# A change to a kernel

A Trainium2 kernel in Tile. Each change is traced through the code before it is run; then its result is given, and at the end why.

## The inputs

From the reference program:

~~~python
kernel_name = 'mk_flamingo_gated_d1_seqx_r8_77eb4d'
~~~

The reference program's inputs, by name, type and shape:

~~~text
x: float32 [8, 256, 128]
ctx_1024: float32 [8, 256, 128]
g_xattn: float32 [1]
g_ffn: float32 [1]
L0_xattn_Wq: float32 [128, 128]
L0_xattn_bq: float32 [128]
L0_xattn_Wk: float32 [128, 128]
L0_xattn_bk: float32 [128]
L0_xattn_Wv: float32 [128, 128]
L0_xattn_bv: float32 [128]
L0_xattn_Wo: float32 [128, 128]
L0_xattn_bo: float32 [128]
L0_ffn_Wqkv: float32 [6, 128, 3072]
L0_ffn_q_scale: float32 [6, 64]
L0_ffn_k_scale: float32 [6, 64]
L0_ffn_Wo: float32 [6, 1024, 128]
L0_ffn_ln_g: float32 [6, 128]
L0_ffn_ln_b: float32 [6, 128]
L0_ffn_W1: float32 [6, 128, 682]
L0_ffn_b1: float32 [6, 682]
L0_ffn_W2: float32 [6, 341, 128]
L0_ffn_b2: float32 [6, 128]
~~~

## The kernel

This version passes the check below. Parts that the changes do not touch are left out, as marked.

~~~python
from contextlib import ExitStack
import numpy as np
import concourse.bass as bass
import concourse.tile as tile
from concourse import mybir
from concourse.masks import make_identity
from concourse._compat import with_exitstack
F32 = mybir.dt.float32
BF16 = mybir.dt.bfloat16
I32 = mybir.dt.int32
AF = mybir.ActivationFunctionType
ALU = mybir.AluOpType
AX = mybir.AxisListType
PSUM = bass.MemoryType.PSUM
P = 128
B, T, D = 8, 256, 128
NT = T // P
XH, XD = 16, 8
DEPTH, HEADS, DH, WIN = 6, 16, 64, 32
INNER = HEADS * DH
NPAIR = HEADS // 2
FF = int(D * 4 * 2 / 3)
FCH = [(0, 128), (128, 128), (256, FF - 256)]
EPS = 1e-5
MASKED = -1e30
@with_exitstack
def tile_gated_block(ctx: ExitStack, tc: tile.TileContext, a: dict, out: bass.AP):
    nc = tc.nc
    const = ctx.enter_context(tc.tile_pool(name="const", bufs=1))
    state = ctx.enter_context(tc.tile_pool(name="state", bufs=1))
    wpool = ctx.enter_context(tc.tile_pool(name="weights", bufs=2))
    small = ctx.enter_context(tc.tile_pool(name="small", bufs=4))
    ident = const.tile([P, P], F32, name="ident")
    make_identity(nc, ident)
    ident_b = const.tile([P, P], BF16, name="ident_b")
    nc.vector.tensor_copy(ident_b, ident)
    half_neg = const.tile([P, 4], F32, name="half_neg")
    nc.gpsimd.memset(half_neg, -0.5)
    gate = {}
    for n in ("g_xattn", "g_ffn"):
        raw = const.tile([P, 1], F32, name=f"raw_{n}")
        nc.gpsimd.dma_start(raw, a[n].partition_broadcast(P))
        gate[n] = const.tile([P, 1], F32, name=f"tanh_{n}")
        nc.scalar.activation(gate[n], raw, AF.Tanh)
    def load_const(name, shape, src, dtype=F32):
        t = const.tile(shape, dtype, name=name)
        nc.gpsimd.dma_start(t, src)
        return t
    rope = {
        n: load_const(n, [P, NT, DH], a[n].rearrange("(t p) d -> p t d", p=P))
        for n in ("c_cos_q", "c_sin_q", "c_cos_k", "c_sin_k")
    }
    mask = load_const("mask", [P, WIN + P], a["c_mask"], BF16)
    mask_own = const.tile([P, 4, P], BF16, name="mask_own")
    mask_ext = const.tile([P, 3, WIN + P], BF16, name="mask_ext")
    for i in range(4):
        nc.vector.tensor_copy(mask_own[:, i, :], mask[:, WIN:])
    for i in range(3):
        nc.vector.tensor_copy(mask_ext[:, i, :], mask)
    qk_scale = {
        n: load_const(n, [P, DEPTH, DH], a[f"L0_ffn_{n}"].partition_broadcast(P))
        for n in ("q_scale", "k_scale")
    }
    with nc.allow_non_contiguous_dma(reason="small vectors onto partitions"):
        ln_g = load_const("ln_g", [P, DEPTH], a["L0_ffn_ln_g"].rearrange("l p -> p l"))
        ln_b = load_const("ln_b", [P, DEPTH], a["L0_ffn_ln_b"].rearrange("l p -> p l"))
        b2 = load_const("b2", [P, DEPTH], a["L0_ffn_b2"].rearrange("l p -> p l"))
        b1 = const.tile([P, 2, 3, DEPTH], F32, name="b1")
        for s in range(2):
            for c, (o, n) in enumerate(FCH):
                nc.gpsimd.dma_start(
                    b1[:n, s, c, :],
                    a["L0_ffn_b1"][:, s * FF + o : s * FF + o + n].rearrange("l p -> p l"),
                )
    x1 = [state.tile([P, NT, D], F32, name=f"x1_{b}") for b in range(B)]
# ... lines 76 to 94 stand in the diff
        for i, s in enumerate(srcs):
            stats = small.tile([P, 6], F32, tag="stats", name="stats")
            nc.vector.bn_stats(stats, s)
            nc.vector.bn_aggr(mv[:, i, :], stats)
        rstd = small.tile([P, n], F32, tag=f"rstd{tag}", name="rstd")
        nc.vector.tensor_scalar(rstd, mv[:, :, 1], EPS, None, ALU.add)
        nc.gpsimd.tensor_tensor(rstd, rstd, half_neg[:, :n], ALU.pow)
        for i, s in enumerate(srcs):
            nc.vector.tensor_scalar(
                dst[:, i, :], s, mv[:, i, 0:1], rstd[:, i : i + 1], ALU.subtract, ALU.mult
            )
    def load_layer(l):
        w = {}
        w["qkv"] = wpool.tile([P, 3 * INNER], F32, tag="qkv", name="w_qkv")
        for i in range(3):
            nc.sync.dma_start(
                w["qkv"][:, i * INNER : (i + 1) * INNER],
                a["L0_ffn_Wqkv"][l][:, i * INNER : (i + 1) * INNER],
            )
        w["o"] = wpool.tile([P, NPAIR, D], F32, tag="o", name="w_o")
        nc.sync.dma_start(w["o"], a["L0_ffn_Wo"][l].rearrange("(c p) d -> p c d", p=P))
        w["1"] = wpool.tile([P, 2 * FF], F32, tag="w1", name="w_1")
        nc.sync.dma_start(w["1"], a["L0_ffn_W1"][l])
        w["2"] = wpool.tile([P, 3, D], F32, tag="w2", name="w_2")
        for c, (o, n) in enumerate(FCH):
            nc.sync.dma_start(w["2"][:n, c, :], a["L0_ffn_W2"][l][o : o + n, :])
        for s in ("q", "k"):
            sc = qk_scale[f"{s}_scale"][:, l : l + 1, :]
            for n in ("cos", "sin"):
                w[n + s] = wpool.tile([P, NT, DH], F32, tag=n + s, name=n + s)
            nc.gpsimd.tensor_tensor(
                w["cos" + s], rope[f"c_cos_{s}"], sc.to_broadcast([P, NT, DH]), ALU.mult
            )
            for lo, hi in ((0, 32), (32, 0)):
                nc.gpsimd.tensor_tensor(
                    w["sin" + s][:, :, lo : lo + 32],
                    rope[f"c_sin_{s}"][:, :, lo : lo + 32],
                    sc[:, :, hi : hi + 32].to_broadcast([P, NT, 32]),
                    ALU.mult,
                )
        return w
    with ExitStack() as c1:
        xc = c1.enter_context(tc.tile_pool(name="x_const", bufs=1))
        io = c1.enter_context(tc.tile_pool(name="x_io", bufs=2))
        wk = c1.enter_context(tc.tile_pool(name="x_work", bufs=2))
        pp = c1.enter_context(tc.tile_pool(name="x_probs", bufs=10))
        ps_s = c1.enter_context(tc.tile_pool(name="x_ps_s", bufs=2, space=PSUM))
        ps_o = c1.enter_context(tc.tile_pool(name="x_ps_o", bufs=2, space=PSUM))
        ps_m = c1.enter_context(tc.tile_pool(name="x_ps_m", bufs=2, space=PSUM))
        w_nat = {}
        for n in ("Wq", "Wk", "Wv", "Wo"):
            w_nat[n] = xc.tile([P, D], F32, name=f"nat_{n}")
            nc.sync.dma_start(w_nat[n], a[f"L0_xattn_{n}"])
        bias_pad = {}
        for n in ("bq", "bk"):
            bias_pad[n] = xc.tile([P, 4], F32, name=f"pad_{n}")
            nc.vector.memset(bias_pad[n], 0.0)
            src = a[f"L0_xattn_{n}"].rearrange("(g j i) -> j i g", j=4, i=XD)
            for j in range(4):
                nc.gpsimd.dma_start(bias_pad[n][32 * j : 32 * j + XD, :], src[j])
        row8 = xc.tile([1, 4], F32, name="row8")
        nc.vector.memset(row8, 1.0)
        for j in range(4):
            nc.sync.dma_start(bias_pad["bk"][32 * j + XD : 32 * j + XD + 1, :], row8)
        bias_row = {}
        for n in ("bv", "bo"):
            bias_row[n] = xc.tile([P, D], F32, name=f"row_{n}")
            nc.gpsimd.dma_start(bias_row[n], a[f"L0_xattn_{n}"].partition_broadcast(P))
        w_t = {}
        for n in ("Wq", "Wk", "Wv", "Wo"):
            pt = ps_m.tile([P, D], F32, tag="m", name="pw")
            nc.tensor.transpose(pt, w_nat[n], ident)
            if n in ("Wq", "Wk"):
                w_t[n] = xc.tile([P, 4, 4, 32], F32, name=f"t_{n}")
                nc.vector.memset(w_t[n], 0.0)
                nc.vector.tensor_copy(
                    w_t[n][:, :, :, 0:XD], pt.rearrange("p (g j i) -> p g j i", g=4, j=4)
                )
            else:
                w_t[n] = xc.tile([P, D], F32, name=f"t_{n}")
                nc.vector.tensor_copy(w_t[n], pt)
        v_aug, nmaxp = [], []
        for i in range(2):
            v_aug.append(xc.tile([P, NT, XH, 32], F32, name=f"v_aug{i}"))
            nc.vector.memset(v_aug[i], 0.0)
            nc.vector.memset(v_aug[i][:, :, :, XD : XD + 1], 1.0)
            nmaxp.append(xc.tile([P, NT, 4, 4, 32], F32, name=f"nmaxp{i}"))
            nc.gpsimd.memset(nmaxp[i], 0.0)
        def cross(b):
            xin = io.tile([P, NT, D], F32, tag="xin", name="xin")
            cin = io.tile([P, NT, D], F32, tag="cin", name="cin")
            nc.sync.dma_start(xin, a["x"][b].rearrange("(t p) d -> p t d", p=P))
            nc.sync.dma_start(cin, a["ctx_1024"][b].rearrange("(t p) d -> p t d", p=P))
            y = wk.tile([P, NT, D], F32, tag="y", name="y")
            layer_norm(y, [xin[:, t, :] for t in range(NT)], "x")
            act_t = {}
            for n, src in (("y", y), ("c", cin)):
                pt = ps_m.tile([P, T], F32, tag="m", name="pt")
                for t in range(NT):
                    nc.tensor.transpose(pt[:, t * P : (t + 1) * P], src[:, t, :], ident)
                act_t[n] = wk.tile([P, T], F32, tag=f"{n}T", name=f"{n}T")
                nc.scalar.copy(act_t[n], pt)
            qT = wk.tile([P, 4, T], F32, tag="qT", name="qT")
            kT = wk.tile([P, 4, T], F32, tag="kT", name="kT")
            for g2 in range(2):
                for dst, wn, src, bias in (
                    (qT, "Wq", "y", "bq"),
                    (kT, "Wk", "c", "bk"),
                ):
                    pm = ps_m.tile([P, 2, T], F32, tag="m", name="pm")
                    for i in range(2):
                        g = 2 * g2 + i
                        nc.tensor.matmul(
                            pm[:, i, :],
# ... lines 209 to 213 left out
                    for i in range(2):
                        g = 2 * g2 + i
                        if dst is qT:
                            nc.vector.tensor_scalar(
                                qT[:, g, :], pm[:, i, :], bias_pad[bias][:, g : g + 1],
                                XD ** -0.5, ALU.add, ALU.mult,
                            )
                        else:
                            nc.vector.tensor_scalar(
                                kT[:, g, :], pm[:, i, :], bias_pad[bias][:, g : g + 1],
                                None, ALU.add,
                            )
            v = v_aug[b % 2]
            pm = ps_m.tile([P, NT, D], F32, tag="m", name="pv")
            for t in range(NT):
                nc.tensor.matmul(
                    pm[:, t, :], act_t["c"][:, t * P : (t + 1) * P], w_t["Wv"],
                    start=True, stop=True,
                )
            for t in range(NT):
                nc.vector.tensor_tensor(
                    v[:, t, :, :XD], pm[:, t, :].rearrange("p (h d) -> p h d", d=XD),
                    bias_row["bv"].rearrange("p (h d) -> p h d", d=XD), ALU.add,
                )
            nmax = nmaxp[b % 2]
            for t in range(NT):
                for g0 in (0, 2):
                    for j0 in (0, 2):
                        pss = ps_s.tile([P, 2, 2, T], F32, tag="s", name="pss")
                        for i in range(2):
                            for jj in range(2):
                                r0 = 32 * (j0 + jj)
                                nc.tensor.matmul(
                                    pss[:, jj, i, :],
                                    qT[r0 : r0 + 32, g0 + i, t * P : (t + 1) * P],
                                    kT[r0 : r0 + 32, g0 + i, :],
                                    start=True, stop=True,
                                )
                        nc.vector.tensor_reduce(
                            nmax[:, t, g0 : g0 + 2, j0 : j0 + 2, XD : XD + 1].rearrange(
                                "p g j o -> p j g o"
                            ),
                            pss, AX.X, ALU.max, negate=True,
                        )
                pn = ps_m.tile([P, 4, P], F32, tag="m", name="pn")
                for g in range(4):
                    nc.tensor.transpose(
                        pn[:, g, :], nmax[:, t, g].rearrange("p j i -> p (j i)"), ident
                    )
                q = qT[:, :, t * P : (t + 1) * P]
                nc.vector.tensor_tensor(q, pn, q, ALU.add)
            yield
            oT = wk.tile([P, 4, T], F32, tag="oT4", name="oT4")
            for g0 in (0, 2):
                prT = {}
                for kt in range(NT):
                    for j0 in (0, 2):
                        pss = ps_s.tile([P, 2, 2, T], F32, tag="s", name="pssT")
                        for i in range(2):
                            for jj in range(2):
                                r0 = 32 * (j0 + jj)
                                nc.tensor.matmul(
                                    pss[:, jj, i, :],
                                    kT[r0 : r0 + 32, g0 + i, kt * P : (kt + 1) * P],
                                    qT[r0 : r0 + 32, g0 + i, :],
                                    start=True, stop=True,
                                )
                        pr = pp.tile([P, 2, 2, T], F32, tag="pr", name="prT")
                        nc.scalar.activation(pr, pss, AF.Exp)
                        prT[kt, j0] = pr
                po = ps_o.tile([P, 2, T], F32, tag="o", name="po")
                for i in range(2):
                    for kt in range(NT):
                        for j in range(4):
                            nc.tensor.matmul(
                                po[32 * j : 32 * (j + 1), i, :],
                                v[:, kt, 4 * (g0 + i) + j, :],
                                prT[kt, j - j % 2][:, j % 2, i, :],
                                start=(kt == 0), stop=(kt == NT - 1),
                            )
                nc.scalar.copy(oT[:, g0 : g0 + 2, :], po)
            y2 = wk.tile([P, NT, D], F32, tag="y2", name="y2")
            for t in range(NT):
                po = ps_m.tile([P, XH, 32], F32, tag="m", name="pon")
                for g in range(4):
                    nc.tensor.transpose(
                        po[:, 4 * g : 4 * (g + 1), :].rearrange("p h i -> p (h i)"),
                        oT[:, g, t * P : (t + 1) * P], ident,
                    )
                rs = small.tile([P, XH, 1], F32, tag="x_rs", name="rs")
                nc.vector.reciprocal(rs, po[:, :, XD : XD + 1])
                o = wk.tile([P, XH, XD], F32, tag="o", name="o")
                nc.vector.tensor_tensor(
                    o, po[:, :, :XD], rs.to_broadcast([P, XH, XD]), ALU.mult
                )
                pt = ps_m.tile([P, P], F32, tag="m", name="pot")
                nc.tensor.transpose(pt, o.rearrange("p h d -> p (h d)"), ident)
                oTt = wk.tile([P, P], F32, tag="oT", name="oT")
                nc.scalar.copy(oTt, pt)
                pm = ps_m.tile([P, D], F32, tag="m", name="pout")
                nc.tensor.matmul(pm, oTt, w_t["Wo"], start=True, stop=True)
                att = wk.tile([P, D], F32, tag="att", name="att")
                nc.vector.tensor_tensor(att, pm, bias_row["bo"], ALU.add)
                nc.vector.scalar_tensor_tensor(
                    x1[b][:, t, :], att, gate["g_xattn"], xin[:, t, :], ALU.mult, ALU.add
                )
            layer_norm(y2, [x1[b][:, t, :] for t in range(NT)], "x")
            pt = ps_m.tile([P, T], F32, tag="m", name="pst")
            for t in range(NT):
                nc.tensor.transpose(pt[:, t * P : (t + 1) * P], y2[:, t, :], ident)
            nc.vector.tensor_copy(st[b][0:64, 0:T], pt[0:64, :])
            nc.vector.tensor_copy(st[b][64:128, 1 : T + 1], pt[64:128, :])
            yield
        seqs = [cross(b) for b in range(B)]
        for b in range(B + 1):
            if b < B:
                next(seqs[b])
            if b == 0:
                w = load_layer(0)
            if b > 0:
                next(seqs[b - 1])
    wk = ctx.enter_context(tc.tile_pool(name="work", bufs=2))
    tmp = ctx.enter_context(tc.tile_pool(name="tmp", bufs=2))
    pp = ctx.enter_context(tc.tile_pool(name="probs", bufs=3))
    ps_p = ctx.enter_context(tc.tile_pool(name="ps_p", bufs=2, space=PSUM))
    ps_s = ctx.enter_context(tc.tile_pool(name="ps_s", bufs=2, space=PSUM))
    ps_m = ctx.enter_context(tc.tile_pool(name="ps_m", bufs=2, space=PSUM))
# ... lines 341 to 346 stand in the diff
            if bias is None:
                nc.vector.tensor_tensor(s, pm[lo : lo + 64, :], s, ALU.add)
            else:
# ... lines 350 to 495 stand in the diff
                    for par in range(2):
                        h = 2 * pair + par
                        o = po[par * DH : (par + 1) * DH, c, :]
                        nc.tensor.matmul(
                            o[:, P:] if kt else o[:, : P + WIN],
                            v[:, kt, h * DH : (h + 1) * DH],
# ... lines 502 to 562 stand in the diff
            pt = ps_m.tile([P, NT, 64], F32, tag="m", name="pres")
            for t in range(NT):
                nc.tensor.transpose(
                    pt[:, t, :],
                    st[b][lo : lo + 64, t * P + c : (t + 1) * P + c],
                    ident[lo : lo + 64, lo : lo + 64],
                )
            nc.vector.scalar_tensor_tensor(
                res[:, :, lo : lo + 64], pt, gate["g_ffn"], x1[b][:, :, lo : lo + 64],
                ALU.mult, ALU.add,
            )
        nc.sync.dma_start(out[b].rearrange("(t p) d -> p t d", p=P), res)
def _constants():
    f = np.float32
    half = np.arange(0, DH, 2, dtype=f)
    inv_freq = f(1.0) / f(10000.0) ** (half / f(DH))
    t = np.arange(T, dtype=f)
    freqs = t[:, None] * inv_freq[None, :]
    freqs = np.concatenate([freqs, freqs], -1)
    base = (half + f(0.4 * DH)) / f(1.4 * DH)
    power = (t - f(T // 2)) / f(WIN // 2)
    scale = base[None, :] ** power[:, None]
    scale = np.concatenate([scale, scale], -1)
    cos, sin = np.cos(freqs), np.sin(freqs)
    sin = np.concatenate([-sin[:, : DH // 2], sin[:, DH // 2 :]], -1)
    qk = f(8.0)
    i, j = np.arange(P)[:, None], np.arange(P + WIN)[None, :] - WIN
    win = i // WIN * WIN
    seen = (j <= i) & (j >= i - WIN) & (j >= win - WIN)
    mask = np.where(seen, f(0.0), f(MASKED)).astype(mybir.dt.np(BF16))
    return {
        "c_cos_q": (cos * scale * qk).astype(f),
        "c_sin_q": (sin * scale * qk).astype(f),
        "c_cos_k": (cos / scale).astype(f),
        "c_sin_k": (sin / scale).astype(f),
        "c_mask": mask,
    }
def kernel(**inputs):
    import concourse.bacc as bacc
    from concourse.bass_utils import run_bass_kernel_spmd
    arrays = {n: np.ascontiguousarray(v) for n, v in inputs.items()}
    arrays.update(_constants())
    nc = bacc.Bacc("TRN2", target_bir_lowering=False, num_devices=1)
    aps = {
        n: nc.dram_tensor(f"in_{n}", v.shape, mybir.dt.from_np(v.dtype), kind="ExternalInput").ap()
        for n, v in arrays.items()
    }
    out = nc.dram_tensor("out", (B, T, D), F32, kind="ExternalOutput").ap()
    with tile.TileContext(nc) as tc:
        tile_gated_block(tc, aps, out)
    r = run_bass_kernel_spmd(nc, [{f"in_{n}": v for n, v in arrays.items()}], core_ids=[0])
    return r.results[0]["out"]
~~~

## The check

Each version is built for the chip and then run in the instruction-level simulator with its race detector on. The run must end, and the outputs must be finite and agree with the reference within bounds. A version can fail by a data race, a semaphore race, a deadlock, NaN or inf, wrong values, a read of memory that it has not written, or a refusal by the build. The simulator fills memory that was never written with NaN and refuses most reads of bytes that still belong to an earlier tile. Tile gives a tile its slot at its first write; tiles of one tag take their slots in the order in which the code first writes them, while other ready work may be reordered; a deadlock over slots is found when the kernel is built.

## Change 1, to the kernel above

~~~diff
--- before.py
+++ after.py
@@ -76,19 +76,6 @@
     st = [state.tile([P, T + 1], F32, name=f"st_{b}") for b in range(B)]
     for b in range(B):
         nc.gpsimd.memset(st[b][64:, 0:1], 0.0)
-    def inverse_sqrt(x, least):
-        x = x.rearrange("p i h -> p (i h)")
-        y = small.tile([P, 2 * HEADS], F32, tag="rn", name="rn")
-        t = small.tile([P, 2 * HEADS], F32, tag="rn_t", name="rn_t")
-        nc.vector.tensor_scalar(x, x, least, None, ALU.max)
-        yi = y.bitcast(I32)
-        nc.vector.tensor_scalar(yi, x.bitcast(I32), 1, None, ALU.logical_shift_right)
-        nc.vector.tensor_scalar(yi, yi, -1.0, float(0x5F3759DF), ALU.mult, ALU.add)
-        for _ in range(3):
-            nc.vector.tensor_tensor(t, x, y, ALU.mult)
-            nc.vector.scalar_tensor_tensor(t, t, -0.5, y, ALU.mult, ALU.mult)
-            nc.vector.scalar_tensor_tensor(y, t, 1.5, y, ALU.add, ALU.mult)
-        return y.rearrange("p (i h) -> p i h", i=2)
     def layer_norm(dst, srcs, tag):
         n = len(srcs)
         mv = small.tile([P, n, 2], F32, tag=f"mv{tag}", name="mv")
@@ -341,6 +328,20 @@
     prT0 = state.tile([P, HEADS, P + WIN], F32, name="prT0")
     prT1 = state.tile([P, HEADS, P], F32, name="prT1")
     nc.gpsimd.memset(prT0[: P - WIN, :, P:], 0.0)
+    GROUPS = [(0, 0, 4), (0, 4, 4), (1, 0, 3), (1, 3, 3), (1, 6, 2)]
+    def columns(t):
+        return {
+            2 * (g0 + i) + par: 2 * g0 + par * n + i
+            for gt, g0, n in GROUPS
+            if gt == t
+            for par in range(2)
+            for i in range(n)
+        }
+    col0, col1 = columns(0), columns(1)
+    SLOTS = 5
+    pieces = []
+    def at(k, time, fn, *args):
+        pieces.append((k * SLOTS + time, len(pieces), fn, args))
     def add_to_stream(b, pm, bias=None):
         for lo, c in ((0, 0), (64, 1)):
             s = st[b][lo : lo + 64, c : c + T]
@@ -350,146 +351,179 @@
                 nc.vector.scalar_tensor_tensor(
                     s, pm[lo : lo + 64, :], bias[lo : lo + 64, :], s, ALU.add, ALU.add
                 )
-    def project(b, t, w, qT, kT, v):
-        xs = st[b][:, t * P : (t + 1) * P]
-        ss = small.tile([P, 2, HEADS], F32, tag="ss", name="ss")
-        rot = []
-        for i, s in enumerate(("q", "k")):
-            sq = tmp.tile([P, HEADS, DH], F32, tag="sq", name="sq", bufs=1)
-            u = tmp.tile([P, HEADS, DH], F32, tag="u", name="u", bufs=3)
-            r = tmp.tile([P, HEADS, DH], F32, tag="r", name="r")
-            for c in range(2):
-                o = i * INNER + c * 512
-                hs = slice(c * 8, (c + 1) * 8)
-                pj = ps_p.tile([P, 8, DH], F32, tag="pj", name="pj")
-                nc.tensor.matmul(pj, xs, w["qkv"][:, o : o + 512], start=True, stop=True)
-                nc.scalar.activation(sq[:, hs, :], pj, AF.Square)
-                nc.vector.tensor_tensor(
-                    u[:, hs, :], pj, w["cos" + s][:, t : t + 1, :].to_broadcast([P, 8, DH]),
-                    ALU.mult,
-                )
-                swapped = pj.rearrange("p h (two d) -> p h two d", two=2)[:, :, ::-1, :]
-                nc.vector.tensor_tensor(
-                    r[:, hs, :].rearrange("p h (two d) -> p h two d", two=2), swapped,
-                    w["sin" + s][:, t : t + 1, :]
-                    .rearrange("p o (two d) -> p o two d", two=2)
-                    .to_broadcast([P, 8, 2, DH // 2]),
-                    ALU.mult,
-                )
-            nc.vector.tensor_reduce(ss[:, i, :], sq, AX.X, ALU.add)
-            nc.gpsimd.tensor_tensor(u, u, r, ALU.add)
-            rot.append(u)
-        for c in range(2):
-            o = 2 * INNER + c * 512
+    def sequence(k, l, b, weights):
+        c_ = {}
+        def project(c, half):
+            t, i, s = CHUNKS[c]
+            w = weights[l]
+            if half == 0:
+                c_["sq", c] = tmp.tile([P, HEADS, DH], F32, tag="sq", name="sq", bufs=1)
+                c_["u", c] = tmp.tile([P, HEADS, DH], F32, tag="u", name="u", bufs=5)
+                c_["r", c] = tmp.tile([P, HEADS, DH], F32, tag="r", name="r")
+            o = i * INNER + half * 512
+            pj = ps_p.tile([P, 8, DH], F32, tag="pj", name="pj")
+            c_["pj", c, half] = pj
+            nc.tensor.matmul(
+                pj, st[b][:, t * P : (t + 1) * P], w["qkv"][:, o : o + 512],
+                start=True, stop=True,
+            )
+        def square(c, half):
+            hs = slice(half * 8, (half + 1) * 8)
+            nc.scalar.activation(c_["sq", c][:, hs, :], c_["pj", c, half], AF.Square)
+        def rotate(c, half):
+            t, i, s = CHUNKS[c]
+            w = weights[l]
+            hs = slice(half * 8, (half + 1) * 8)
+            pj = c_.pop(("pj", c, half))
+            nc.vector.tensor_tensor(
+                c_["u", c][:, hs, :], pj,
+                w["cos" + s][:, t : t + 1, :].to_broadcast([P, 8, DH]), ALU.mult,
+            )
+            swapped = pj.rearrange("p h (two d) -> p h two d", two=2)[:, :, ::-1, :]
+            nc.vector.tensor_tensor(
+                c_["r", c][:, hs, :].rearrange("p h (two d) -> p h two d", two=2), swapped,
+                w["sin" + s][:, t : t + 1, :]
+                .rearrange("p o (two d) -> p o two d", two=2)
+                .to_broadcast([P, 8, 2, DH // 2]),
+                ALU.mult,
+            )
+        def squares_sum(c):
+            t, i, s = CHUNKS[c]
+            if c == 0:
+                c_["ss"] = small.tile([P, NT, 2, HEADS, 2], F32, tag="ss", name="ss")
+            nc.vector.tensor_reduce(c_["ss"][:, t, i, :, 0], c_.pop(("sq", c)), AX.X, ALU.add)
+        def rotate_add(c):
+            u = c_["u", c]
+            nc.gpsimd.tensor_tensor(u, u, c_.pop(("r", c)), ALU.add)
+        def norms():
+            ss = c_.pop("ss").rearrange("p t i h x -> p (t i h) x")[:, :, 0]
+            nc.scalar.activation(ss, ss, AF.Sqrt)
+            c_["nrm"] = ss
+        def norms_inverse():
+            ss = c_.pop("nrm")
+            nc.vector.tensor_scalar(ss, ss, 1e-12, None, ALU.max)
+            rn = small.tile([P, NT, 2, HEADS], F32, tag="rn", name="rn")
+            nc.vector.reciprocal(rn.rearrange("p t i h -> p (t i h)"), ss)
+            c_["rn"] = rn
+        def normalize(c):
+            t, i, s = CHUNKS[c]
+            u = c_["u", c]
+            rn = c_["rn"][:, t, i, :].unsqueeze(2).to_broadcast([P, HEADS, DH])
+            nc.gpsimd.tensor_tensor(u, u, rn, ALU.mult)
+        def qk_transpose(c, half):
+            uf = c_["u", c].rearrange("p h d -> p (h d)")
+            pt = ps_m.tile([P, 4, P], F32, tag="m", name="pqt")
+            for j in range(4):
+                cc = half * 4 + j
+                nc.tensor.transpose(pt[:, j, :], uf[:, cc * P : (cc + 1) * P], ident)
+            c_["pqt", c, half] = pt
+        def qk_evacuate(c, half):
+            t, i, s = CHUNKS[c]
+            n = s + "T"
+            if n not in c_:
+                c_[n] = wk.tile([P, NPAIR, T], F32, tag=n, name=n)
+            nc.scalar.copy(
+                c_[n][:, half * 4 : half * 4 + 4, t * P : (t + 1) * P], c_.pop(("pqt", c, half))
+            )
+        def v_project(t, half):
+            w = weights[l]
+            o = 2 * INNER + half * 512
             pj = ps_p.tile([P, 512], F32, tag="pj", name="pv")
-            nc.tensor.matmul(pj, xs, w["qkv"][:, o : o + 512], start=True, stop=True)
-            nc.scalar.copy(v[:, t, c * 512 : (c + 1) * 512], pj)
-        rn = inverse_sqrt(ss, 1e-24)
-        for i, (eng, dst) in enumerate(((nc.vector, qT), (nc.vector, kT))):
-            u = rot[i]
-            eng.tensor_tensor(
-                u, u, rn[:, i, :].unsqueeze(2).to_broadcast([P, HEADS, DH]), ALU.mult
-            )
-            uf = u.rearrange("p h d -> p (h d)")
-            for c4 in range(2):
-                pt = ps_m.tile([P, 4, P], F32, tag="m", name="pqt")
-                for c in range(4):
-                    cc = c4 * 4 + c
-                    nc.tensor.transpose(pt[:, c, :], uf[:, cc * P : (cc + 1) * P], ident)
-                nc.scalar.copy(dst[:, c4 * 4 : c4 * 4 + 4, t * P : (t + 1) * P], pt)
-    GROUPS = ([(0, 4), (4, 4)], [(0, 3), (3, 3), (6, 2)])
-    def columns(t):
-        return {
-            2 * (g0 + i) + par: 2 * g0 + par * n + i
-            for g0, n in GROUPS[t]
-            for par in range(2)
-            for i in range(n)
-        }
-    def attend(t, qT, kT):
-        nk = P if t == 0 else P + WIN
-        k0 = 0 if t == 0 else P - WIN
-        msk = mask_own if t == 0 else mask_ext
-        nmax = small.tile([P, HEADS], F32, tag="nmax", name="nmax")
-        sums = small.tile([P, HEADS], F32, tag="sums", name="sums")
-        rs = small.tile([P, HEADS], F32, tag="rs", name="rs")
-        def scores(g0, n):
-            sl = slice(2 * g0, 2 * g0 + 2 * n)
+            nc.tensor.matmul(
+                pj, st[b][:, t * P : (t + 1) * P], w["qkv"][:, o : o + 512],
+                start=True, stop=True,
+            )
+            c_["pv", t, half] = pj
+        def v_evacuate(t, half):
+            if "v" not in c_:
+                c_["v"] = wk.tile([P, NT, INNER], F32, tag="v", name="v")
+            nc.scalar.copy(c_["v"][:, t, half * 512 : (half + 1) * 512], c_.pop(("pv", t, half)))
+        def scores(g):
+            t, g0, n = GROUPS[g]
+            nk = P if t == 0 else P + WIN
+            k0 = 0 if t == 0 else P - WIN
+            msk = mask_own if t == 0 else mask_ext
+            if g in (0, 2):
+                for x in ("nmax", "sums", "rs"):
+                    c_[x, t] = small.tile([P, HEADS], F32, tag=x, name=x)
             pss = ps_s.tile([P, 2, 512], F32, tag="s", name="pss")
             pss = pss[:, :, : n * nk].rearrange("p a (h k) -> p a h k", k=nk)
+            c_["pss", g] = pss
             for par in range(2):
                 nc.tensor.matmul(pss[:, par], ident_b, msk[:, :n, :], start=True, stop=False)
             for i in range(n):
                 for par in range(2):
                     nc.tensor.matmul(
                         pss[:, par, i, :],
-                        qT[par * DH : (par + 1) * DH, g0 + i, t * P : (t + 1) * P],
-                        kT[par * DH : (par + 1) * DH, g0 + i, k0 : k0 + nk],
+                        c_["qT"][par * DH : (par + 1) * DH, g0 + i, t * P : (t + 1) * P],
+                        c_["kT"][par * DH : (par + 1) * DH, g0 + i, k0 : k0 + nk],
                         start=False,
                         stop=(i == n - 1),
                     )
+        def maxima(g):
+            t, g0, n = GROUPS[g]
             nc.vector.tensor_reduce(
-                nmax[:, sl].rearrange("p (a h) -> p a h", a=2), pss, AX.X, ALU.max, negate=True
-            )
+                c_["nmax", t][:, 2 * g0 : 2 * (g0 + n)].rearrange("p (a h) -> p a h", a=2),
+                c_["pss", g], AX.X, ALU.max, negate=True,
+            )
+        def exponentials(g):
+            t, g0, n = GROUPS[g]
+            nk = P if t == 0 else P + WIN
             pr = pp.tile([P, 8 * P], F32, tag="pr", name="pr")
             pr = pr[:, : 2 * n * nk].rearrange("p (c k) -> p c k", k=nk)
+            c_["pr", g] = pr
+            pss = c_.pop(("pss", g))
             for par in range(2):
                 for i in range(n):
                     c = par * n + i
+                    col = slice(2 * g0 + c, 2 * g0 + c + 1)
                     nc.scalar.activation(
                         pr[:, c, :], pss[:, par, i, :], AF.Exp,
-                        bias=nmax[:, 2 * g0 + c : 2 * g0 + c + 1],
-                        accum_out=sums[:, 2 * g0 + c : 2 * g0 + c + 1],
+                        bias=c_["nmax", t][:, col], accum_out=c_["sums", t][:, col],
                     )
-            nc.vector.reciprocal(rs[:, sl], sums[:, sl])
+        def sums_inverse(g):
+            t, g0, n = GROUPS[g]
+            sl = slice(2 * g0, 2 * (g0 + n))
+            nc.vector.reciprocal(c_["rs", t][:, sl], c_["sums", t][:, sl])
+        def divide(g):
+            t, g0, n = GROUPS[g]
+            nk = P if t == 0 else P + WIN
+            rs = c_["rs", t][:, 2 * g0 : 2 * (g0 + n)]
+            pr = c_["pr", g]
             nc.gpsimd.tensor_tensor(
-                pr, pr, rs[:, sl].unsqueeze(2).to_broadcast([P, 2 * n, nk]), ALU.mult
-            )
-            return pr
-        def transposed(g0, n, pr):
+                pr, pr, rs.unsqueeze(2).to_broadcast([P, 2 * n, nk]), ALU.mult
+            )
+        def p_transpose(g, par):
+            t, g0, n = GROUPS[g]
+            nk = P if t == 0 else P + WIN
+            pt = ps_m.tile([P, 4, P], F32, tag="m", name="ppt")
+            for i in range(n):
+                nc.tensor.transpose(pt[:, i, :], c_["pr", g][:, par * n + i, nk - P :], ident)
+            c_["ppt", g, par] = pt
+        def p_evacuate(g, par):
+            t, g0, n = GROUPS[g]
+            c0 = 2 * g0 + par * n
+            dst = prT1 if t else prT0
+            nc.vector.tensor_copy(dst[:, c0 : c0 + n, :P], c_.pop(("ppt", g, par))[:, :n, :])
+        def corners(g):
+            t, g0, n = GROUPS[g]
+            pr = c_["pr", g]
             for par in range(2):
-                c0 = 2 * g0 + par * n
-                pt = ps_m.tile([P, 4, P], F32, tag="m", name="ppt")
-                for i in range(n):
-                    nc.tensor.transpose(pt[:, i, :], pr[:, par * n + i, nk - P :], ident)
-                dst = prT1 if t else prT0
-                nc.vector.tensor_copy(dst[:, c0 : c0 + n, :P], pt[:, :n, :])
-            if t:
-                where = columns(0)
-                for par in range(2):
-                    for i in range(n):
-                        at = where[2 * (g0 + i) + par]
-                        if i and at == last + 1:
-                            run += 1
-                        else:
-                            if i:
-                                corner(par * n + i - run, last - run + 1, run, pr)
-                            run = 1
-                        last = at
-                    corner(par * n + n - run, last - run + 1, run, pr)
-        def corner(c, at, n, pr):
-            nc.vector.transpose(
-                prT0[P - WIN :, at : at + n, P:], pr[:WIN, c : c + n, :WIN]
-            )
-        pend = []
-        for g in GROUPS[t]:
-            pend.append((*g, scores(*g)))
-            if len(pend) > 1:
-                transposed(*pend.pop(0))
-        for p in pend:
-            transposed(*p)
-    def attention(b, w):
-        qT = wk.tile([P, NPAIR, T], F32, tag="qT", name="qT")
-        kT = wk.tile([P, NPAIR, T], F32, tag="kT", name="kT")
-        v = wk.tile([P, NT, INNER], F32, tag="v", name="v")
-        oT = wk.tile([P, NPAIR, T], F32, tag="oT", name="oT", bufs=1)
-        for t in range(NT):
-            project(b, t, w, qT, kT, v)
-        yield
-        for t in range(NT):
-            attend(t, qT, kT)
-        col0, col1 = columns(0), columns(1)
-        for c2 in range(NPAIR // 2):
+                where = [col0[2 * (g0 + i) + par] for i in range(n)]
+                i = 0
+                while i < n:
+                    m = 1
+                    while i + m < n and where[i + m] == where[i] + m:
+                        m += 1
+                    c = par * n + i
+                    nc.vector.transpose(
+                        prT0[P - WIN :, where[i] : where[i] + m, P:], pr[:WIN, c : c + m, :WIN]
+                    )
+                    i += m
+        def attend(c2):
             po = ps_m.tile([P, 2, T], F32, tag="m", name="po")
+            c_["po", c2] = po
+            v = c_["v"]
             for c in range(2):
                 pair = 2 * c2 + c
                 for kt in range(NT):
@@ -502,61 +536,156 @@
                             prT1[:, col1[h], :] if kt else prT0[:, col0[h], :],
                             start=(kt == 0), stop=(kt == NT - 1), skip_group_check=True,
                         )
-            nc.scalar.copy(oT[:, 2 * c2 : 2 * c2 + 2, :], po)
-        pm = ps_m.tile([P, T], F32, tag="m", name="pwo")
-        for c in range(NPAIR):
-            nc.tensor.matmul(
-                pm, w["o"][:, c, :], oT[:, c, :], start=(c == 0), stop=(c == NPAIR - 1)
-            )
-        add_to_stream(b, pm)
-        yield
-    def feed_forward(b0, l, w):
-        tiles = [(b0 + i, t) for i in range(2) for t in range(NT)]
-        n = len(tiles)
-        px = ps_m.tile([P, n, P], F32, tag="m", name="px")
-        for i, (b, t) in enumerate(tiles):
-            nc.tensor.transpose(px[:, i, :], st[b][:, t * P : (t + 1) * P], ident)
-        xn = wk.tile([P, n, D], F32, tag="xn", name="xn", bufs=1)
-        layer_norm(xn, [px[:, i, :] for i in range(n)], "f")
-        px = ps_m.tile([P, n, P], F32, tag="m", name="pxt")
-        for i in range(n):
-            nc.tensor.transpose(px[:, i, :], xn[:, i, :], ident)
-        xnT = wk.tile([P, n * P], F32, tag="xnT", name="xnT")
-        nc.vector.tensor_scalar(
-            xnT, px.rearrange("p n t -> p (n t)"), ln_g[:, l : l + 1], ln_b[:, l : l + 1],
-            ALU.mult, ALU.add,
-        )
-        hid = wk.tile([P, 3, n * P], F32, tag="hid", name="hid", bufs=1)
-        for c, (o, m) in enumerate(FCH):
-            ps = ps_s.tile([P, 2, n * P], F32, tag="s", name="pga")
-            pg, pa = ps[:, 0, :], ps[:, 1, :]
-            nc.tensor.matmul(
-                pg[:m], w["1"][:, FF + o : FF + o + m], xnT, start=True, stop=True
-            )
-            gl = tmp.tile([P, n * P], F32, tag="gl", name="gl")
-            nc.scalar.activation(gl[:m], pg[:m], AF.Gelu, bias=b1[:m, 1, c, l : l + 1])
-            nc.tensor.matmul(pa[:m], w["1"][:, o : o + m], xnT, start=True, stop=True)
-            nc.vector.scalar_tensor_tensor(
-                hid[:m, c, :], pa[:m], b1[:m, 0, c, l : l + 1], gl[:m], ALU.add, ALU.mult
-            )
-        pm = ps_m.tile([P, n * P], F32, tag="m", name="pw2")
-        for c, (o, m) in enumerate(FCH):
-            nc.tensor.matmul(
-                pm, w["2"][:m, c, :], hid[:m, c, :], start=(c == 0), stop=(c == 2)
-            )
-        for i in range(2):
-            add_to_stream(b0 + i, pm[:, i * T : (i + 1) * T], b2[:, l : l + 1])
+        def o_evacuate(c2):
+            if "oT" not in c_:
+                c_["oT"] = wk.tile([P, NPAIR, T], F32, tag="oT", name="oT", bufs=1)
+            nc.scalar.copy(c_["oT"][:, 2 * c2 : 2 * c2 + 2, :], c_.pop(("po", c2)))
+        def o_project():
+            pm = ps_m.tile([P, T], F32, tag="m", name="pwo")
+            c_["pwo"] = pm
+            for c in range(NPAIR):
+                nc.tensor.matmul(
+                    pm, weights[l]["o"][:, c, :], c_["oT"][:, c, :],
+                    start=(c == 0), stop=(c == NPAIR - 1),
+                )
+        def o_add():
+            add_to_stream(b, c_.pop("pwo"))
+        def f_transpose():
+            px = ps_m.tile([P, NT, P], F32, tag="m", name="px")
+            c_["px"] = px
+            for t in range(NT):
+                nc.tensor.transpose(px[:, t, :], st[b][:, t * P : (t + 1) * P], ident)
+        def f_stats():
+            mv = small.tile([P, NT, 2], F32, tag="mvf", name="mv")
+            c_["mv"] = mv
+            for t in range(NT):
+                stats = small.tile([P, 6], F32, tag="stats", name="stats")
+                nc.vector.bn_stats(stats, c_["px"][:, t, :])
+                nc.vector.bn_aggr(mv[:, t, :], stats)
+            rstd = small.tile([P, NT], F32, tag="rstdf", name="rstd")
+            c_["rstd"] = rstd
+            nc.vector.tensor_scalar(rstd, mv[:, :, 1], EPS, None, ALU.add)
+            nc.gpsimd.tensor_tensor(rstd, rstd, half_neg[:, :NT], ALU.pow)
+        def f_norm():
+            xn = wk.tile([P, NT, D], F32, tag="xn", name="xn", bufs=1)
+            c_["xn"] = xn
+            px, mv, rstd = c_.pop("px"), c_.pop("mv"), c_.pop("rstd")
+            for t in range(NT):
+                nc.vector.tensor_scalar(
+                    xn[:, t, :], px[:, t, :], mv[:, t, 0:1], rstd[:, t : t + 1],
+                    ALU.subtract, ALU.mult,
+                )
+        def f_back():
+            px = ps_m.tile([P, NT, P], F32, tag="m", name="pxt")
+            c_["pxt"] = px
+            for t in range(NT):
+                nc.tensor.transpose(px[:, t, :], c_["xn"][:, t, :], ident)
+        def f_affine():
+            xnT = wk.tile([P, T], F32, tag="xnT", name="xnT")
+            c_["xnT"] = xnT
+            nc.vector.tensor_scalar(
+                xnT, c_.pop("pxt").rearrange("p n t -> p (n t)"),
+                ln_g[:, l : l + 1], ln_b[:, l : l + 1], ALU.mult, ALU.add,
+            )
+        def f_up():
+            w = weights[l]["1"]
+            pga = ps_s.tile([P, 4, T], F32, tag="s", name="pga")
+            pa = ps_m.tile([P, 2, T], F32, tag="m", name="pa")
+            c_["pg"] = [pga[:, 0, :], pga[:, 1, :], pga[:, 2, :]]
+            c_["pa"] = [pga[:, 3, :], pa[:, 0, :], pa[:, 1, :]]
+            for s, dst in ((1, c_["pg"]), (0, c_["pa"])):
+                for c, (o, m) in enumerate(FCH):
+                    nc.tensor.matmul(
+                        dst[c][:m], w[:, s * FF + o : s * FF + o + m], c_["xnT"],
+                        start=True, stop=True,
+                    )
+        def f_gelu():
+            gl = tmp.tile([P, 3, T], F32, tag="gl", name="gl", bufs=1)
+            c_["gl"] = gl
+            for c, (o, m) in enumerate(FCH):
+                nc.scalar.activation(
+                    gl[:m, c, :], c_["pg"][c][:m], AF.Gelu, bias=b1[:m, 1, c, l : l + 1]
+                )
+        def f_gate():
+            hid = wk.tile([P, 3, T], F32, tag="hid", name="hid", bufs=1)
+            c_["hid"] = hid
+            for c, (o, m) in enumerate(FCH):
+                nc.vector.scalar_tensor_tensor(
+                    hid[:m, c, :], c_["pa"][c][:m], b1[:m, 0, c, l : l + 1],
+                    c_["gl"][:m, c, :], ALU.add, ALU.mult,
+                )
+        def f_down():
+            pm = ps_m.tile([P, T], F32, tag="m", name="pw2")
+            c_["pw2"] = pm
+            for c, (o, m) in enumerate(FCH):
+                nc.tensor.matmul(
+                    pm, weights[l]["2"][:m, c, :], c_["hid"][:m, c, :],
+                    start=(c == 0), stop=(c == 2),
+                )
+        def f_add():
+            add_to_stream(b, c_.pop("pw2"), b2[:, l : l + 1])
+        CHUNKS = [(0, 1, "k"), (0, 0, "q"), (1, 1, "k"), (1, 0, "q")]
+        for c in range(4):
+            for half in range(2):
+                x = c + 0.3 * half
+                at(k, x, project, c, half)
+                at(k, x + 0.15, square, c, half)
+                at(k, x + 0.25, rotate, c, half)
+            at(k, c + 0.7, squares_sum, c)
+            at(k, c + 0.65, rotate_add, c)
+        at(k, 4.0, norms)
+        at(k, 4.1, norms_inverse)
+        for c in range(4):
+            x = 4.2 + 0.5 * c
+            at(k, x, normalize, c)
+            for half in range(2):
+                at(k, x + 0.4 + 0.1 * half, qk_transpose, c, half)
+                at(k, x + 0.5 + 0.1 * half, qk_evacuate, c, half)
+        A0 = 7.0
+        for t in range(NT):
+            for half in range(2):
+                x = A0 + 1.5 + t + 0.5 * half
+                at(k, x, v_project, t, half)
+                at(k, x + 0.15, v_evacuate, t, half)
+        for g in range(5):
+            x = A0 + g
+            at(k, x, scores, g)
+            at(k, x + 0.2, maxima, g)
+            at(k, x + 0.4, exponentials, g)
+            at(k, x + 0.9, sums_inverse, g)
+            at(k, x + 0.95, divide, g)
+            for par in range(2):
+                at(k, x + 1.35 + 0.12 * par, p_transpose, g, par)
+                at(k, x + 1.45 + 0.12 * par, p_evacuate, g, par)
+            if g >= 2:
+                at(k, x + 1.3, corners, g)
+        for c2, x in enumerate((3.7, 4.7, 4.85, 5.7)):
+            at(k, A0 + x, attend, c2)
+            at(k, A0 + x + 0.2, o_evacuate, c2)
+        at(k, A0 + 6.0, o_project)
+        at(k, A0 + 6.6, o_add)
+        F0 = 16.5
+        at(k, F0, f_transpose)
+        at(k, F0 + 0.2, f_stats)
+        at(k, F0 + 0.8, f_norm)
+        at(k, F0 + 1.0, f_back)
+        at(k, F0 + 1.2, f_affine)
+        at(k, F0 + 1.9, f_up)
+        at(k, F0 + 2.4, f_gelu)
+        at(k, F0 + 2.7, f_gate)
+        at(k, F0 + 3.0, f_down)
+        at(k, F0 + 3.3, f_add)
+    layers = {0: w}
+    def load(l):
+        layers[l] = load_layer(l)
     for l in range(DEPTH):
-        w_next = load_layer(l + 1) if l + 1 < DEPTH else None
-        seqs = [attention(b, w) for b in range(B)]
-        for b in range(B + 1):
-            if b < B:
-                next(seqs[b])
-            if b > 0:
-                next(seqs[b - 1])
-        for b0 in range(0, B, 2):
-            feed_forward(b0, l, w)
-        w = w_next
+        if l:
+            at((l - 1) * B, 17, load, l)
+        for b in range(B):
+            sequence(l * B + b, l, b, layers)
+    with tc.manual_schedule():
+        for _, _, fn, args in sorted(pieces, key=lambda p: p[:2]):
+            fn(*args)
     for b in range(B):
         res = wk.tile([P, NT, D], F32, tag="res", name="res")
         for lo, c in ((0, 0), (64, 1)):
~~~

### Trace

1. The hunks in order.
 - Hunk 1 removes `inverse_sqrt`, which used tags `rn` and `rn_t`.
 - Hunk 2 adds flat `GROUPS`, `col0`/`col1`, `SLOTS = 5` and `at`, which stamps a piece with time `k*5 + time`.
 - Hunk 3 replaces `project`, `attend` and `attention` with pieces of `sequence`. They use PSUM tags `pj`, `s` and `m`, SBUF tags `sq`, `u` (bufs 5), `r`, `ss`, `rn`, `nmax`, `sums`, `rs`, `pr`, `qT`, `kT`, `v`, and the shared `prT0`/`prT1`.
 - Hunk 4 splits output projection and feed forward per sequence (`oT`, `xn`, `xnT`, `hid`, `gl`, `pga`, `pa`), then places all pieces, loads weights at time 17, and emits the sorted list in `tc.manual_schedule()`.

2. Norms. `ss` is [P,2,2,16,2]. `squares_sum` writes index 0 of the last dimension for all four chunks at 0.7 to 3.7. `norms` at 4.0 reads only `[:, :, 0]`, so the unwritten odd column is never read. Sqrt, max with 1e-12, then reciprocal matches a clamped norm. `rn` is written at 4.1, before `normalize` at 4.2.

3. Weights. `load` for layer l stands at 40(l-1)+17. Layer l-2 is last read by `f_down` of k = 8(l-1)-1, at 40(l-1)-5+19.5 = 40(l-1)+14.5. First use of layer l is at 40(l-1)+40. Two buffers suffice.

4. Does `prT0`/`prT1` get overwritten before use? Evacuations run from 8.45 to 12.57, corners at 10.3, 11.3, 12.3. `attend` 0 (pairs 0,1) at 10.7 follows g=2 (pairs 0 to 2). `attend` 1 and 2 at 11.7 and 11.85 follow g=3 (pairs 3 to 5) at 11.57. `attend` 3 at 12.7 follows g=4 at 12.57. The next sequence's first write is at 13.45, after the last read at 12.7. Closed in program order. The fixed corner zeros outside the copied blocks remain from the memset.

5. SBUF tags. `u` chunk c lives from c+0.25 to 4.7+0.5c. When the next sequence first writes its own at 5.25, chunks 2, 3 plus the new one make three of five. `sq` is reduced at c+0.7 before the next square at c+1.15. `pr` has at most two live of three. `oT` lives 10.9 to 13.0, and the next begins at 15.9. `qT` and `kT` end at `scores` 11, before k+2 writes at 14.7.

6. Space in bytes with 32-byte padding: const 8608, state 35072, weights 45440, small 4736, work 65536, tmp 35840, probs 12288. The sum is 207520. The Trainium skill's SBUF page gives about 208 KiB usable. It fits by about 5,300.

7. PSUM space: `pj` 2x1 bank, `s` 2x2 banks, `m` 2x1 bank, eight in all. `pga` is 4*256*4 = 4096 bytes and fits tag `s`. `pa` is 2048 bytes, one bank. Tag `s` modulo 5: scores live [2,2.4], [3,3.4], [4,4.4], [0,0.4], [1,1.4], and `pga` [3.4,4.2]. At most two are live. `pj`: v at 3.5 to 3.65 overlaps only the project at 3.3 to 3.55.

8. Tag `m`, two slots, shared by four sequences in flight. Lifetimes modulo 5: `pqt` 4.6-4.8, 0.1-0.3, 0.6-0.8, 1.1-1.3. `ppt` 3.35-3.45 and 3.47-3.57, then the same at 4.35, 0.35, 1.35, 2.35. `po` 0.7-0.9, 1.7-1.9, 1.85-2.05, 2.7-2.9. `pwo` 3.0-3.6. `px` 1.5-2.3. `pxt` 2.5-2.7. `pa` 3.4-4.2. `pw2` 4.5-4.8.

9. Are three live near 1.85? `px` is live, `po` 1 is live until 1.9, and `po` 2 starts at 1.85. The tensor queue stalls at `attend(2)`. The evacuation of `po` 1 is on the scalar queue and needs only `attend(1)`, already ahead. With a slot taken from the free pool this is only a stall, so it does not by itself settle the outcome.

10. Near 3.4, with real times: `o_project` of k=1 at 5+13.0 = 18.0 takes slot A for `pwo`. `p_transpose(0,0)` of k=2 at 10+8.35 = 18.35 takes slot B. `f_up` of k=0 at 18.4 writes `pa`, and needs a third slot. `p_evacuate(0,0)` at 18.45 on the vector queue frees B, so `pa` gets B. Then `p_transpose(0,1)` at 18.47 needs a slot. A is held by `pwo` until `o_add` of k=1 at 5+13.6 = 18.6. B is held by `pa` until `f_gate` of k=0 at 19.2.

11. Can either release come first? `o_add` is `nc.vector.tensor_tensor(s, pm[lo : lo + 64, :], s, ALU.add)`. `f_gate` is also on the vector queue. Ahead of both there stands `p_evacuate(0,1)` of k=2 at 10+8.57 = 18.57, `nc.vector.tensor_copy(dst[:, c0 : c0 + n, :P], ...)`, which reads the very tile that `p_transpose(0,1)` has yet to write. The Trainium skill's PSUM page states that the VectorE queue is strict FIFO, and matmuls run in program order. So the transpose waits for `o_add`, `o_add` stands behind `p_evacuate(0,1)`, and that waits for the transpose.

12. Does something break the cycle? The choice of free slot does not: both holders release through vector instructions later than 18.57. Reordering `o_add` ahead of the evacuation would, since they are independent. But the pieces are emitted under `manual_schedule()`, sorted by time, which by its name keeps the written order on each engine. How the builder treats that call is not printed.

13. Weighing: data order, space and tags other than `m` hold. The tag `m` cycle occurs the first time three sequences overlap and is met on every run if the written order is kept. The forecast is a slot deadlock found at build. The remaining doubt is whether the builder reorders within the manual schedule.

Verdict before the run: it deadlocks (chance of passing: 16 in 100).

### Result

The version deadlocked.

~~~text
DeadlockException: Deadlock detected!
Tile w_qkv_6369 (needed by I-6370, InstDMACopy from kernel.py::97) is waiting for a slot of tag 'qkv' of pool 'weights' (bufs=2); all of that tag's slots are held by w_qkv_3211, w_qkv_337.
Tile ppt_3339 (needed by I-3340, InstMatmult from kernel.py::501) is waiting for a slot of tag 'm' of pool 'ps_m' (bufs=2); all of that tag's slots are held by pa_3321, pwo_3284.
If the tiles on a line above must be live at the same time, raise bufs= for their tag or give some of them another tag.
  line 740, in kernel: with tile.TileContext(nc) as tc:
~~~

## Trying a fix

Steps 10 to 12 found this cycle: `ppt_3339` lacks a slot of tag `m` while `pa_3321` and `pwo_3284` hold both; `w_qkv_6369` is stalled behind it. A repair must release `pwo` before `p_transpose`; moving `o_add` needs no third bank.

~~~diff
--- before.py
+++ after.py
@@ -664,5 +664,5 @@
             at(k, A0 + x + 0.2, o_evacuate, c2)
         at(k, A0 + 6.0, o_project)
-        at(k, A0 + 6.6, o_add)
+        at(k, A0 + 6.3, o_add)
         F0 = 16.5
         at(k, F0, f_transpose)
~~~

Modulo 5, `pwo` now lives 3.0 to 3.3, before the first `ppt` at 3.35. At 3.47 only `pa` and the second `ppt` are live. The brief third tiles at 3.4 and 1.85 each wait for an evacuation that does not depend on them. `o_add` still follows `o_project` and precedes `f_transpose`. No space is added. Wrong values or a race hidden by the deadlock remain the risk. Chance of passing: 84 in 100.

The patched version passed the check.

The run confirms that releasing `pwo` at 13.3 lets the build finish and the values pass; it was not run on a chip. The patch cures the fault. The forecast's "brief third tiles at 3.4" is false: `pwo` has gone by 3.3, so only `ppt` and `pa` are live there. The forecast's "must release `pwo` before `p_transpose`" is too strict: by the timetable, placing `f_up` after 3.57 would also keep at most two of `pwo`, `ppt` and `pa` live.

## Why change 1 failed

The deciding rule is that an instruction waiting for a slot must not stand, through in-order queues, ahead of the releases of every slot of its tag. The fixed order is read from `manual_schedule()`, and the result bears it out. The Trainium skill's PSUM page gives VectorE as strict FIFO.

Before the change no `manual_schedule()` fixed the order, and the code wrote `add_to_stream(b, pm)` directly after the output projection's matmuls, with no other sequence's `m` tile written between them.

On a chip. The build stops while the instructions are being ordered, so no program exists and nothing reaches a chip.

The trace in hindsight. The trace's forecast was right, and steps 10 and 11 decided it. Step 7 is true of v at 3.5 to 3.65 but leaves out another overlap on `pj`: `v_project(1, 1)` at 10.0 to 10.15 meets the next-but-one sequence's project at 10.0 to 10.25, still two `pj` slots. Step 13 is false in "the first time three sequences overlap": three overlap from 10.0, and at 18.47 sequence 3 has run since 15.0, making four. The failing result settles step 12's doubt: the written order was kept. Step 9 is supported too, since the patched version keeps the crowding of `px` and two `po` tiles at 16.85 and passes.

To carry over. When a software pipeline is written as a fixed timetable, list every tile of a shared PSUM tag across all overlapping sequences. Where a further tile finds all slots held, check whether every holder's release waits, through in-order engines or data, for the stalled write or for that tile's own evacuation.
